# A change to a kernel

A Trainium2 kernel in Tile for eight cores. Each change is traced through the code before it is run; then its result is given, and at the end why.

## The inputs

From the reference program:

~~~python
kernel_name = 'mk_flamingo_gated_d1_seqx_r4_d4dccf'
~~~

The reference program's inputs, by name, type and shape, before any split over the cores:

~~~text
x: bfloat16 [4, 512, 512]
ctx_2048: bfloat16 [4, 1601, 512]
g_xattn: bfloat16 [1]
g_ffn: bfloat16 [1]
L0_ffn_w_gate: bfloat16 [512, 2048]
L0_ffn_w_up: bfloat16 [512, 2048]
L0_ffn_w_down: bfloat16 [2048, 512]
~~~

## The kernel

This version passes the check below.

~~~python
from contextlib import ExitStack
import numpy as np
import ml_dtypes
from concourse import bass, mybir
BF = mybir.dt.bfloat16
F32 = mybir.dt.float32
I32 = mybir.dt.int32
U16 = mybir.dt.uint16
ALU = mybir.AluOpType
ACT = mybir.ActivationFunctionType
ENG = mybir.EngineType
PSUM = bass.MemoryType.PSUM
DEN_LO, DEN_HI = 1e-15, 1e15
SCALE = 1.0 / float(np.sqrt(32.0))
NKC = 13
def input_shard_spec():
    return {
        "x": (("core_a", "core_b"), None, None),
        "ctx_2048": (("core_a", "core_b"), None, None),
    }
def mask_table():
    p = np.arange(128)[:, None]
    pos = np.arange(128)
    tabs = []
    for par in range(2):
        vis = lambda t: (p <= 2 * t[None, :] + par + 1).astype(np.float32)
        m = [np.tile(vis((pos + 32)[:32]), (1, 4)), np.tile(vis((pos - 32)[32:]), (1, 4)), np.tile(vis((pos - 96)[96:]), (1, 4))]
        tabs.append(np.concatenate(m, 1))
    return np.stack(tabs).astype(ml_dtypes.bfloat16)
def tail_mask_table():
    key = np.arange(512)[None, :]
    row = np.arange(128)[:, None]
    return np.stack([np.stack([(key <= 2 * (128 * b + row) + par).astype(np.float32) for b in range(2)])
                     for par in range(2)]).astype(ml_dtypes.bfloat16)
def kernel(tc, ins, outs):
    nc = tc.nc
    x, ctx = ins["x"], ins["ctx_2048"]
    wg, wu, wd = ins["L0_ffn_w_gate"], ins["L0_ffn_w_up"], ins["L0_ffn_w_down"]
    out = outs[0]
    pid = nc.partition_id()
    par = nc.snap(pid % 2)
    table = nc.inline_tensor(mask_table(), name="masks")
    tail_table = nc.inline_tensor(tail_mask_table(), name="tailmasks")
    eye = nc.inline_tensor(np.eye(128, dtype=np.float32).astype(ml_dtypes.bfloat16), name="eye")
    with ExitStack() as es:
        one = es.enter_context(tc.tile_pool(name="one", bufs=1))
        ppool = es.enter_context(tc.tile_pool(name="pp", bufs=4))
        work = es.enter_context(tc.tile_pool(name="work", bufs=2))
        ps3 = es.enter_context(tc.tile_pool(name="ps3", bufs=3, space=PSUM))
        ps1 = es.enter_context(tc.tile_pool(name="ps1", bufs=1, space=PSUM))
        es.enter_context(tc.manual_schedule(engines={ENG.PE, ENG.Activation, ENG.DVE, ENG.SP}))
        xin = one.tile([128, 2, 2, 512], BF, name="xin")
        xv = x.rearrange("o (b p two) d -> p (o b) two d", b=2, two=2)
        C = one.tile([128, NKC, 512], BF, name="C")
        cv = ctx.rearrange("o s d -> (o s) d")
        ident = one.tile([128, 128], BF, name="ident")
        def load_x(eng, b):
            eng.dma_start(out=xin[:, b], in_=xv[:, b])
        def load_c(eng, a, b):
            eng.dma_start(out=C[:, a:b, :], in_=cv[a * 128:b * 128, :].rearrange("(k p) d -> p k d", p=128))
        load_x(nc.sync, 0)
        nc.scalar.dma_start(out=ident[:], in_=eye[:])
        load_c(nc.sync, 0, 2)
        load_c(nc.sync, 2, 4)
        load_c(nc.scalar, 4, 6)
        cst = one.tile([128, 640], BF, name="cst")
        mh = one.tile([128, 1], F32, name="mh")
        nc.gpsimd.memset(mh[:], -0.5)
        zero = one.tile([128, 512], BF, name="zero")
        nc.vector.memset(zero[:], 0.0)
        ones = one.tile([128, 128], BF, name="ones")
        nc.gpsimd.memset(ones[:], 1.0)
        warm2 = one.tile([128, 2], F32, name="warm2")
        nc.scalar.activation(warm2[:], zero[:, 0:2], ACT.Tanh)
        load_c(nc.sync, 6, 8)
        load_c(nc.sync, 8, 10)
        load_c(nc.sync, 10, 12)
        nc.gpsimd.memset(C[64:128, 12, :], 0.0)
        nc.sync.dma_start(out=C[:65, 12, :], in_=cv[1536:1601, :])
        load_x(nc.sync, 1)
        nc.gpsimd.dma_start(out=cst[:], in_=table[:][bass.ds(par, 1)].rearrange("o p f -> (o p) f"))
        gx = one.tile([128, 2], BF, name="gx")
        nc.sync.dma_start(out=gx[:, 0:1], in_=ins["g_xattn"][:].partition_broadcast(128))
        nc.sync.dma_start(out=gx[:, 1:2], in_=ins["g_ffn"][:].partition_broadcast(128))
        Wg = one.tile([128, 4, 2048], BF, name="Wg")
        Wu = one.tile([128, 4, 2048], BF, name="Wu")
        Wd = one.tile([128, 4, 4, 512], BF, name="Wd")
        wgv = wg.rearrange("(k p) i -> p k i", p=128)
        wuv = wu.rearrange("(k p) i -> p k i", p=128)
        wdv = wd.rearrange("(s p c) d -> p s c d", p=128, c=4)
        for s in range(2):
            nc.sync.dma_start(out=Wg[:, 2 * s:2 * s + 2, :], in_=wgv[:, 2 * s:2 * s + 2, :])
            nc.sync.dma_start(out=Wu[:, 2 * s:2 * s + 2, :], in_=wuv[:, 2 * s:2 * s + 2, :])
        for s in range(2):
            nc.sync.dma_start(out=Wd[:, 2 * s:2 * s + 2], in_=wdv[:, 2 * s:2 * s + 2])
        V1 = one.tile([128, NKC, 16, 33], BF, name="V1")
        KT = one.tile([128, 4, NKC * 128], BF, name="KT")
        QT = one.tile([128, 4, 2, 128], BF, name="QT")
        nc.gpsimd.memset(V1[:, 0:12, :, 32:33], 1.0)
        nc.gpsimd.memset(V1[:, 12, :, 32:33], 0.0)
        nc.gpsimd.memset(V1[0:65, 12, :, 32:33], 1.0)
        PZ = [one.tile([128, 2, 4, 128], BF, name=f"PZ{i}") for i in range(2)]
        for z in PZ:
            nc.vector.memset(z[:], 0.0)
        tg = one.tile([128, 2], F32, name="tg")
        def v1_copy(k0, k1):
            nc.gpsimd.tensor_copy(V1[:, k0:k1, :, 0:32], C[:, k0:k1, :].rearrange("p k (h d) -> p k h d", d=32))
        def rsqrt(v, name):
            ve = work.tile([128, 1], F32, name=name + "e")
            nc.vector.tensor_scalar(out=ve[:], in0=v, scalar1=1e-5, scalar2=None, op0=ALU.add)
            r = work.tile([128, 1], F32, name=name + "r")
            rsqrt.last = nc.gpsimd.tensor_tensor(out=r[:], in0=ve[:], in1=mh[:], op=ALU.pow)
            return r
        def ln1(b):
            st = work.tile([128, 6], F32, name="st")
            mv = work.tile([128, 2], F32, name="mv")
            nc.vector.bn_stats(st[:], xin[:, b, bass.ds(par, 1), :].rearrange("p o d -> p (o d)"))
            nc.vector.bn_aggr(mv[:], st[:])
            r = rsqrt(mv[:, 1:2], f"ln1{b}")
            xn = work.tile([128, 512], BF, name="xn")
            nc.vector.tensor_scalar(out=xn[:], in0=xin[:, b, bass.ds(par, 1), :].rearrange("p o d -> p (o d)"), scalar1=mv[:, 0:1], scalar2=r[:, 0:1],
                                    op0=ALU.subtract, op1=ALU.mult)
            return xn
        def q_transposes(xn, pool, tag):
            tp = pool.tile([128, 4, 128], BF, name="tp", tag=tag)
            for k in range(4):
                nc.tensor.transpose(tp[:, k, :], xn[:, k * 128:(k + 1) * 128], ident[:])
            return tp
        def k_transposes(i):
            n = min(2, NKC - 2 * i)
            T = ps1.tile([128, 2, 4, 128], BF, name="T", tag="FAFAFAF"[i])
            for kk in range(n):
                for hc in range(4):
                    nc.tensor.transpose(T[:, kk, hc, :], C[:, 2 * i + kk, hc * 128:(hc + 1) * 128], ident[:])
            return T
        def k_evac(i, T, lo, hi, eng):
            n = min(2, NKC - 2 * i)
            src = T[:, 0:n, lo:hi].rearrange("p k c f -> p c k f")
            dst = KT[:, lo:hi, 2 * i * 128:(2 * i + n) * 128].rearrange("p c (k f) -> p c k f", k=n)
            if eng is nc.scalar:
                nc.scalar.copy(dst, src)
            else:
                eng.tensor_copy(dst, src)
        x1 = [one.tile([128, 512], F32, name=f"x1_{b}") for b in range(2)]
        st2 = [one.tile([128, 4, 6], F32, name=f"st2_{b}") for b in range(2)]
        rc = one.tile([128, 2, 16, 1], F32, name="rc")
        slots = [(b, hc, i) for b in range(2) for hc in range(4) for i in range(10 + 2 * b)]
        rounds = [slots[4 * r:4 * r + 4] for r in range(len(slots) // 4)]
        Ptile, AVtile, jobs = {}, {}, []
        def scores(r):
            S = [ps3.tile([128, 2, 4, 128], F32, name="S", tag="S") for _ in range(2)]
            P = Ptile[r] = ppool.tile([128, 4, 4, 128], BF, name="P")
            for s, (b, hc, k) in enumerate(rounds[r]):
                last = 8 + 2 * b
                parts = ((k, 0, 128, 0),) if k <= last else ((k, 32, 96, 0), (k + 1, 96, 32, 96))
                for kc, q0, n, o in parts:
                    for j in range(4):
                        p = slice(32 * j, 32 * j + 32)
                        nc.tensor.matmul(S[j // 2][:, j % 2, s, o:o + n], KT[p, hc, kc * 128:(kc + 1) * 128], QT[p, hc, b, q0:q0 + n],
                                         start=True, stop=True, skip_group_check=True)
            for i in range(2):
                nc.scalar.activation(P[:, 2 * i:2 * i + 2], S[i][:], ACT.Exp, scale=SCALE)
            for hb, hhc in sorted(set(x[:2] for x in rounds[r])):
                last = 8 + 2 * hb
                plain = [s for s, x in enumerate(rounds[r]) if x[:2] == (hb, hhc) and x[2] < last]
                masked = [s for s, x in enumerate(rounds[r]) if x[:2] == (hb, hhc) and x[2] >= last]
                if plain:
                    jobs.append((2 * r + 1, r, plain, (0, 1)))
                    jobs.append((2 * r + 2, r, plain, (2, 3)))
                if masked:
                    jobs.append((2 * r + 3, r, masked, (0, 1, 2, 3)))
        def masks(r):
            for s, (b, hc, k) in enumerate(rounds[r]):
                if k == 8 + 2 * b:
                    P, z = Ptile[r], PZ[hc % 2]
                    hq = lambda ap: ap.rearrange("p (h q) -> p h q", h=4)
                    pa = P[:, :, s, 0:32]
                    nc.vector.tensor_tensor(out=pa, in0=pa, in1=hq(cst[:, 0:128]), op=ALU.mult)
                    nc.vector.tensor_tensor(out=z[:, 0, :, 32:128], in0=P[:, :, s + 1, 0:96], in1=hq(cst[:, 128:512]), op=ALU.mult)
                    nc.vector.tensor_tensor(out=z[:, 1, :, 96:128], in0=P[:, :, s + 1, 96:128], in1=hq(cst[:, 512:640]), op=ALU.mult)
        def values(t, finish=False):
            closed = False
            while jobs and jobs[0][0] <= t and not (finish and len(jobs[0][3]) < 4):
                _, r, ss, heads = jobs.pop(0)
                b, hc, _ = rounds[r][ss[0]]
                last = 8 + 2 * b
                first = (b, hc) not in AVtile
                if first:
                    AVtile[b, hc] = ps1.tile([128, 4, 33], F32, name="AV", tag="AF"[hc % 2] if b == 0 else "A")
                AV, P, z = AVtile[b, hc], Ptile[r], PZ[hc % 2]
                for s in ss:
                    k = rounds[r][s][2]
                    for kc in (k,) if k <= last else (k, k + 1):
                        for j in heads:
                            lhs = P[:, j, s, :] if kc <= last else z[:, kc - last - 1, j, :]
                            nc.tensor.matmul(AV[:, j, :], lhs, V1[:, kc, hc * 4 + j, :], start=first, stop=(kc == last + 2),
                                             skip_group_check=True)
                            first = False
                if len(heads) == 4:
                    closed = True
                    r = rc[:, b, hc * 4:hc * 4 + 4]
                    nc.vector.reciprocal(r, AV[:, :, 32:33])
                    o1 = work.tile([128, 4, 32], F32, name="o1")
                    nc.vector.tensor_tensor(out=o1[:], in0=AV[:, :, 0:32], in1=r.to_broadcast([128, 4, 32]), op=ALU.mult)
                    sl = slice(hc * 128, (hc + 1) * 128)
                    nc.vector.scalar_tensor_tensor(out=x1[b][:, sl], in0=o1[:].rearrange("p h d -> p (h d)"), scalar=tg[:, 0:1],
                                                   in1=xin[:, b, bass.ds(par, 1), sl].rearrange("p o d -> p (o d)"), op0=ALU.mult, op1=ALU.add)
                    nc.vector.bn_stats(st2[b][:, hc, :], x1[b][:, sl])
            return closed
        def safe_head(b, h, tm, pen):
            hc, j = h // 4, h % 4
            p = slice(32 * j, 32 * j + 32)
            q = QT[p, hc, b, :]
            S = [ps3.tile([128, 2, 512], F32, name="Ssafe", tag="S") for _ in range(2)]
            for i in range(4):
                w = min(512, NKC * 128 - 512 * i)
                nc.tensor.matmul(S[i // 2][:, i % 2, 0:w], q, KT[p, hc, 512 * i:512 * i + w], start=True, stop=True)
            sc = one.tile([128, 1601], F32, name="sc")
            nc.vector.tensor_scalar(out=sc[:, 0:1024], in0=S[0][:].rearrange("p a b -> p (a b)"), scalar1=SCALE, scalar2=None, op0=ALU.mult)
            nc.vector.tensor_scalar(out=sc[:, 1024:1601], in0=S[1][:].rearrange("p a b -> p (a b)")[:, 0:577], scalar1=SCALE, scalar2=None, op0=ALU.mult)
            nc.vector.tensor_tensor(out=sc[:, 1089:1601], in0=sc[:, 1089:1601], in1=tm[:, b], op=ALU.mult)
            nc.vector.tensor_tensor(out=sc[:, 1089:1601], in0=sc[:, 1089:1601], in1=pen[:, b], op=ALU.add)
            mx = work.tile([128, 1], F32, name="mx")
            nc.vector.tensor_reduce(out=mx[:], in_=sc[:], axis=mybir.AxisListType.X, op=ALU.max)
            nm = work.tile([128, 1], F32, name="nm")
            nc.vector.tensor_scalar(out=nm[:], in0=mx[:], scalar1=-1.0, scalar2=None, op0=ALU.mult)
            P = ppool.tile([128, 4, 4, 128], BF, name="P")[:].rearrange("p a b c -> p (a b c)")[:, 0:NKC * 128]
            PT = ppool.tile([128, 4, 4, 128], BF, name="P")[:].rearrange("p a b c -> p (a b) c")
            nc.vector.memset(P[:, 1601:], 0.0)
            nc.scalar.activation(P[:, 0:1601], sc[:], ACT.Exp, bias=nm[:, 0:1])
            for lo, hi in ((0, 8), (8, NKC)):
                T = ps1.tile([128, 8, 128], BF, name="Tsafe", tag="F")
                for k in range(lo, hi):
                    nc.tensor.transpose(T[:, k - lo, :], P[:, k * 128:(k + 1) * 128], ident[:])
                nc.vector.tensor_copy(PT[:, lo:hi], T[:, 0:hi - lo])
            AV = ps1.tile([128, 33], F32, name="AVsafe", tag="A")
            for k in range(NKC):
                nc.tensor.matmul(AV[:], PT[:, k], V1[:, k, h, :], start=(k == 0), stop=(k == NKC - 1))
            r = rc[:, b, h]
            nc.vector.reciprocal(r, AV[:, 32:33])
            o1 = work.tile([128, 32], F32, name="o1s")
            nc.vector.tensor_scalar(out=o1[:], in0=AV[:, 0:32], scalar1=r, scalar2=None, op0=ALU.mult)
            sl = slice(h * 32, (h + 1) * 32)
            nc.vector.scalar_tensor_tensor(out=x1[b][:, sl], in0=o1[:], scalar=tg[:, 0:1],
                                           in1=xin[:, b, bass.ds(par, 1), sl].rearrange("p o d -> p (o d)"), op0=ALU.mult, op1=ALU.add)
            if j == 3:
                nc.vector.bn_stats(st2[b][:, hc, :], x1[b][:, hc * 128:(hc + 1) * 128])
        hT, hs, last_ops = {}, {}, []
        def ffn_stats(b):
            m2 = work.tile([128, 2], F32, name="m2")
            nc.vector.bn_aggr(m2[:], st2[b][:])
            return m2, rsqrt(m2[:, 1:2], "ln2")
        def ffn_in(b, m2, r2):
            h2 = work.tile([128, 512], BF, name="h2")
            nc.vector.tensor_scalar(out=h2[:], in0=x1[b][:], scalar1=m2[:, 0:1], scalar2=r2[:, 0:1],
                                    op0=ALU.subtract, op1=ALU.mult)
            return h2
        def ffn_transpose(b, h2):
            tp = ps1.tile([128, 4, 128], BF, name="tp2", tag="F")
            for k in range(4):
                nc.tensor.transpose(tp[:, k, :], h2[:, k * 128:(k + 1) * 128], ident[:])
            hT[b] = work.tile([128, 4, 128], BF, name="hT")
            nc.vector.tensor_copy(hT[b][:], tp[:])
            hs[b] = [one.tile([128, 4, 128], BF, name=f"hs{b}{s}") for s in range(4)]
        def sparsify(b, s, h, a):
            Q = work.tile([128, 4, 128], BF, name="Q", bufs=3)
            t1 = work.tile([128, 2, 128], BF, name="t1", bufs=3)
            th2 = work.tile([128, 1, 128], BF, name="th2", bufs=3)
            ge = work.tile([128, 4, 128], BF, name="ge", bufs=3)
            tt = nc.vector.tensor_tensor
            eng = nc.vector if s == 3 or (b, s) == (1, 2) else nc.gpsimd
            return [lambda: tt(out=Q[:, 0:4:3, :], in0=a[:, 0:2, :], in1=a[:, 2:4, :], op=ALU.max),
                    lambda: tt(out=Q[:, 1:3, :], in0=a[:, 0:2, :], in1=a[:, 2:4, :], op=ALU.min),
                    lambda: tt(out=t1[:], in0=Q[:, 0:2, :], in1=Q[:, 2:4, :], op=ALU.max),
                    lambda: tt(out=th2[:, 0, :], in0=t1[:, 0, :], in1=t1[:, 1, :], op=ALU.min),
                    lambda: tt(out=ge[:], in0=a[:], in1=th2[:].to_broadcast([128, 4, 128]), op=ALU.is_ge),
                    lambda: eng.tensor_tensor(out=hs[b][s][:], in0=ge[:], in1=h[:], op=ALU.mult)]
        def run(ops):
            for f in ops:
                f()
        def absolute(a, h):
            nc.vector.tensor_scalar(out=a[:].bitcast(U16), in0=h[:].bitcast(U16), scalar1=0x7FFF, scalar2=None, op0=ALU.bitwise_and)
        def gate_up(b, s, wide):
            if wide:
                G = ps3.tile([128, 2, 4, 128], F32, name="Gw", tag="S")[:, 0]
            else:
                G = ps1.tile([128, 4, 128], F32, name="G", tag="F")[:]
            U = ps3.tile([128, 2, 4, 128], F32, name="Uw", tag="S")[:, 0]
            h = work.tile([128, 4, 128], BF, name="h", bufs=3)
            a = work.tile([128, 4, 128], BF, name="a", bufs=3)
            via_act = b == 1 and s < 3
            a1 = work.tile([128, 4, 128], BF if via_act else F32, name="a1b" if via_act else "a1")
            u = work.tile([128, 4, 128], BF, name="u")
            def gate():
                nc.scalar.activation(a1[:], G, ACT.Silu)
            def prod():
                if via_act:
                    nc.scalar.copy(u[:], U)
                    nc.vector.tensor_tensor(out=h[:], in0=a1[:], in1=u[:], op=ALU.mult)
                else:
                    nc.vector.scalar_tensor_tensor(out=h[:], in0=a1[:], scalar=2.0 if b == 0 else 1.0, in1=U, op0=ALU.mult, op1=ALU.mult)
            def mag():
                if b == 0:
                    nc.scalar.activation(a[:], h[:], ACT.Abs)
                else:
                    absolute(a, h)
            def matmuls():
                for ps, W in ((G, Wg), (U, Wu)):
                    for c in range(4):
                        for k in range(4):
                            nc.tensor.matmul(ps[:, c, :], W[:, k, 512 * s + c:512 * s + 512:4], hT[b][:, k, :],
                                             start=(k == 0), stop=(k == 3), skip_group_check=True)
                        yield
            return matmuls(), gate, [prod, mag] + sparsify(b, s, h, a)
        def gate_up_narrow(s, post):
            gu = work.tile([128, 2, 4, 128], BF, name="gu")
            g2 = work.tile([128, 4, 128], BF, name="g2")
            th = work.tile([128, 4, 128], BF, name="th")
            h = work.tile([128, 4, 128], BF, name="h", bufs=3)
            a = work.tile([128, 4, 128], BF, name="a", bufs=3)
            ops = sparsify(0, s, h, a)
            def half(i, F):
                nc.vector.tensor_copy(gu[:, :, 2 * i:2 * i + 2, :], F[:])
                if i == 1:
                    nc.scalar.activation(th[:], gu[:, 0], ACT.Tanh, scale=0.5)
                    nc.gpsimd.tensor_tensor(out=g2[:], in0=gu[:, 0], in1=gu[:, 1], op=ALU.mult)
            def p2():
                nc.vector.scalar_tensor_tensor(out=h[:], in0=th[:], scalar=1.0, in1=g2[:], op0=ALU.add, op1=ALU.mult)
                absolute(a, h)
            def p3():
                for f in ops:
                    f()
            for i in range(2):
                F = ps1.tile([128, 2, 2, 128], F32, name="Fn", tag="F")
                for w, W in enumerate((Wg, Wu)):
                    for c in range(2):
                        for k in range(4):
                            nc.tensor.matmul(F[:, w, c, :], W[:, k, 512 * s + 2 * i + c:512 * s + 512:4], hT[0][:, k, :],
                                             start=(w == 0 and c == 0 and k == 0), stop=(k == 3), skip_group_check=True)
                        if w == 1 and c == 1:
                            post(1, lambda i=i, F=F: half(i, F))
                            if i == 1:
                                post(3, p2)
                                if s == 2:
                                    last_ops.extend(ops)
                                else:
                                    post(4, p3)
                        yield
        def down(b, Y, s, lo, hi):
            for c in range(4):
                nc.tensor.matmul(Y[:, lo:hi], hs[b][s][:, c, :], Wd[:, s, c, lo:hi], start=(s == 0 and c == 0), stop=(s == 3 and c == 3))
        def store(b, every, lo, hi):
            ov = out.rearrange("b (g p two) d -> g p b two d", g=2, two=2)[b]
            src = every.rearrange("p (b t) d -> p b t d", t=2)
            if hi - lo == 512:
                nc.sync.dma_start(out=ov.rearrange("p b t d -> p b (t d)"), in_=src.rearrange("p b t d -> p b (t d)"))
            else:
                for t, eng in enumerate((nc.sync, nc.scalar)):
                    eng.dma_start(out=ov[:, :, t, lo:hi], in_=src[:, :, t, :])
        wp = ps1.tile([128, 512], F32, name="wp", tag="A")
        for i in range(10):
            nc.tensor.matmul(wp[:], zero[:, 0:128], zero[:], start=True, stop=True)
        xn0 = ln1(0)
        ins0 = rsqrt.last.ins
        T = [k_transposes(0), k_transposes(1)]
        k_evac(0, T[0], 0, 1, nc.scalar)
        k_evac(0, T[0], 1, 4, nc.scalar)
        k_evac(1, T[1], 0, 1, nc.vector)
        tp = q_transposes(xn0, ps3, "S")
        nc.vector.tensor_copy(QT[:, 0:1, 0, :], tp[:, 0:1])
        k_evac(1, T[1], 1, 4, nc.scalar)
        scores(0)
        T2 = k_transposes(2)
        T3 = k_transposes(3)
        k_evac(2, T2, 0, 1, nc.vector)
        k_evac(3, T3, 0, 1, nc.vector)
        nc.vector.tensor_copy(QT[:, 1:4, 0, :], tp[:, 1:4])
        k_evac(2, T2, 1, 4, nc.vector)
        k_evac(3, T3, 1, 4, nc.vector)
        with tc.issue_after(ins0):
            for i in range(7):
                v1_copy(2 * i, min(2 * i + 2, NKC))
        n = 2 * len(rounds)
        filler = iter(())
        h2 = {}
        agenda = {}
        now = [0]
        resume = 0
        b1 = lambda t: t > 21
        def post(i, f):
            nonlocal resume
            fs = agenda.setdefault(now[0] + i, [])
            if i == 1:
                fs.insert(0, f)
                resume = now[0] + 2
            else:
                fs.append(f)
        for t in range(n):
            now[0] = t
            if t % 2 == 0 and t >= 2:
                masks(t // 2 - 1)
            for f in agenda.pop(t, []):
                f()
            if t % 2 and t // 2 + 1 < len(rounds):
                scores(t // 2 + 1)
            for i in {1: (4, 5), 4: (6,)}.get(t, ()):
                T[i % 2] = k_transposes(i)
                k_evac(i, T[i % 2], 0, 1, nc.vector)
            for i in {1: (5, 4), 4: (6,)}.get(t, ()):
                k_evac(i, T[i % 2], 1, 4, nc.vector)
            if t < 3:
                continue
            closed = values(t, finish=True)
            if t >= 26:
                for _ in range(2):
                    if t >= resume:
                        next(filler, None)
            if not (closed and b1(t)):
                values(t)
            if 22 <= t <= 23:
                keep = ps1.tile([128, 512], F32, name="keep", tag="F")
                nc.tensor.matmul(keep[:], zero[:, 0:128], zero[:], start=True, stop=True)
            if t == 3:
                nc.scalar.activation(tg[:], gx[:], ACT.Tanh)
                nc.vector.tensor_scalar(out=tg[:, 1:2], in0=tg[:, 1:2], scalar1=0.5, scalar2=None, op0=ALU.mult)
            if t == 7:
                xn1 = ln1(1)
            if t == 14:
                tp = q_transposes(xn1, ps1, "F")
                nc.vector.tensor_copy(QT[:, :, 1, :], tp[:])
            if t == 22:
                h2[0] = ffn_in(0, *ffn_stats(0))
            if t == 25:
                ffn_transpose(0, h2[0])
                def fill0():
                    for s in range(3):
                        yield from gate_up_narrow(s, post)
                filler = fill0()
        rest = [f for t in sorted(agenda) for f in agenda[t]]
        nc.scalar.activation(warm2[:], zero[:, 0:2], ACT.Silu)
        mm, gate, ops3 = gate_up(0, 3, True)
        for _ in range(6):
            next(mm)
        gate()
        masks(len(rounds) - 1)
        rest[0]()
        values(n + 2)
        m2, r2 = ffn_stats(1)
        ok = one.tile([128, 32], F32, name="ok")
        rcf = rc[:].rearrange("p b h o -> p (b h o)")
        nc.vector.tensor_scalar(out=ok[:], in0=rcf, scalar1=1.0 / DEN_HI, scalar2=None, op0=ALU.is_ge)
        ok2 = one.tile([128, 32], BF, name="ok2")
        nc.vector.scalar_tensor_tensor(out=ok2[:], in0=rcf, scalar=1.0 / DEN_LO, in1=ok[:], op0=ALU.is_le, op1=ALU.mult)
        run(last_ops[:2])
        h2[1] = ffn_in(1, m2, r2)
        for _ in mm:
            pass
        Y0 = ps1.tile([128, 512], F32, name="Y0", tag="A")
        down(0, Y0, 0, 0, 512)
        down(0, Y0, 1, 0, 512)
        ffn_transpose(1, h2[1])
        run([f for pair in zip(last_ops[2:], ops3) for f in pair])
        cnt = ps3.tile([128, 32], F32, name="cnt", tag="S")
        nc.tensor.matmul(cnt[:], ones[:], ok2[:], start=True, stop=True)
        tot = one.tile([128, 1], F32, name="tot")
        nc.vector.tensor_reduce(out=tot[:], in_=cnt[:], axis=mybir.AxisListType.X, op=ALU.min)
        mine = one.tile([128, 8], BF, name="mine")
        nc.vector.tensor_scalar(out=mine[:], in0=tot[:].to_broadcast([128, 8]), scalar1=127.5, scalar2=None, op0=ALU.is_lt)
        tg2 = one.tile([128, 1], F32, name="tg2")
        nc.vector.tensor_scalar(out=tg2[:], in0=tg[:, 1:2], scalar1=2.0, scalar2=None, op0=ALU.mult)
        run(ops3[4:])
        pending = []
        def follow(ops):
            nonlocal pending
            run(pending[:-2])
            run([f for pair in zip(ops[:2], pending[-2:]) for f in pair] if pending else ops[:2])
            pending = ops[2:]
        def gu(b, s, wide):
            mm, gate, ops = gate_up(b, s, wide)
            for i, _ in enumerate(mm):
                if i == 3:
                    gate()
            return ops
        follow(gu(1, 0, False))
        mm, gate, ops11 = gate_up(1, 1, True)
        for _ in range(4):
            next(mm)
        gate()
        down(0, Y0, 2, 0, 512)
        for _ in mm:
            pass
        follow(ops11)
        down(0, Y0, 3, 0, 512)
        res0 = one.tile([128, 512], BF, name="res0")
        nc.vector.scalar_tensor_tensor(out=res0[:], in0=Y0[:], scalar=tg[:, 1:2], in1=x1[0][:], op0=ALU.mult, op1=ALU.add)
        every = [one.tile([128, 8, m], BF, name=f"every{i}") for i, m in enumerate((512, 256, 256, 8))]
        with tc.collective(replica_groups=[list(range(8))], shared_outs=[e[:] for e in every], sems=4) as cc:
            def send(i, res):
                inc = cc.remote_dma_broadcast_einops(every[i][:], res, remote_sem=cc.sems[i], repeat="R p f -> S p R f")
                cc.wait_inc(cc.sems[i], inc, acquire=[every[i][:]])
            send(0, res0[:])
            send(3, mine[:])
            store(0, every[0][:], 0, 512)
            for s in range(2, 4):
                follow(gu(1, s, s % 2 == 1))
            run(pending)
            Y1 = [ps1.tile([128, 512], F32, name=f"Y1{i}", tag="AF"[i]) for i in range(2)]
            for q in range(4):
                for i in range(2):
                    down(1, Y1[i], q, 256 * i, 256 * i + 256)
            res1 = one.tile([128, 2, 256], BF, name="res1")
            for i in range(2):
                sl = slice(256 * i, 256 * i + 256)
                nc.vector.scalar_tensor_tensor(out=res1[:, i], in0=Y1[i][:, sl], scalar=tg2[:, 0:1], in1=x1[1][:, sl], op0=ALU.mult, op1=ALU.add)
                send(1 + i, res1[:, i])
                store(1, every[1 + i][:], 256 * i, 256 * i + 256)
        flag = one.tile([1, 1], I32, name="flag")
        nc.vector.tensor_reduce(out=flag[:], in_=every[3][0:1].rearrange("p r o -> p (r o)"),
                                axis=mybir.AxisListType.X, op=ALU.max)
        bad = nc.values_load(flag[0:1, 0:1], min_val=0, max_val=1)
        with tc.If(bad > 0, preferred_fallthrough_block=False):
            tm = one.tile([128, 2, 512], BF, name="tm")
            pen = one.tile([128, 2, 512], F32, name="pen")
            nc.sync.dma_start(out=tm[:], in_=tail_table[:][bass.ds(par, 1)].rearrange("o b p k -> p (o b) k"))
            nc.vector.tensor_scalar(out=pen[:], in0=tm[:], scalar1=10000.0, scalar2=-10000.0, op0=ALU.mult, op1=ALU.add)
            for b in range(2):
                for h in range(16):
                    safe_head(b, h, tm, pen)
                m2, r2 = ffn_stats(b)
                ffn_transpose(b, ffn_in(b, m2, r2))
                for s in range(4):
                    run(gu(b, s, False))
                Y = ps1.tile([128, 512], F32, name="Y", tag="A")
                for s in range(4):
                    down(b, Y, s, 0, 512)
                scale = tg[:, 1:2] if b == 0 else tg2[:, 0:1]
                nc.vector.scalar_tensor_tensor(out=res0[:], in0=Y[:], scalar=scale, in1=x1[b][:], op0=ALU.mult, op1=ALU.add)
                with tc.collective(replica_groups=[list(range(8))], shared_outs=[every[0][:]], sems=1) as cc:
                    inc = cc.remote_dma_broadcast_einops(every[0][:], res0[:], remote_sem=cc.sems[0], repeat="R p f -> S p R f")
                    cc.wait_inc(cc.sems[0], inc, acquire=[every[0][:]])
                store(b, every[0][:], 0, 512)
~~~

## The check

Each version is built for the chip and then run in the instruction-level simulator with its race detector on. The run must end, and the outputs must be finite and agree with the reference within bounds. A version can fail by a data race, a semaphore race, a deadlock, NaN or inf, wrong values, a read of memory that it has not written, or a refusal by the build. The simulator fills memory that was never written with NaN and refuses most reads of bytes that still belong to an earlier tile. Tile gives a tile its slot at its first write; tiles of one tag take their slots in the order in which the code first writes them, while other ready work may be reordered; a deadlock over slots is found when the kernel is built. The race detector takes semaphore waits and drains, with what follows from them, as order. Queue order serves between TensorE's matmuls and transposes, except in the row-tile case below; on another engine it does not order a compute instruction's write after an earlier compute instruction's read, whatever the distance. It also counts as data races, when nothing orders them, two engines on one PSUM bank and 32-partition quadrant, reads included; two matmuls from different row tiles of one tiling mode into one bank and quadrant; and two Pool instructions in which different Q7 cores both read or both write the same 16 partitions, the cores being counted from each operand's start partition. A wait on an engine's compute instruction covers its earlier compute instructions. Most reads of SBUF or PSUM bytes last written under another tensor's name are refused, padding included.

## Change 1, to the kernel above

~~~diff
--- before.py
+++ after.py
@@ -300,7 +300,7 @@
                 else:
                     nc.vector.scalar_tensor_tensor(out=h[:], in0=a1[:], scalar=2.0 if b == 0 else 1.0, in1=U, op0=ALU.mult, op1=ALU.mult)
             def mag():
-                if b == 0:
+                if b == 0 or s < 3:
                     nc.scalar.activation(a[:], h[:], ACT.Abs)
                 else:
                     absolute(a, h)
@@ -401,6 +401,8 @@
                 masks(t // 2 - 1)
             for f in agenda.pop(t, []):
                 f()
+            if t == 21:
+                values(t, finish=True)
             if t % 2 and t // 2 + 1 < len(rounds):
                 scores(t // 2 + 1)
             for i in {1: (4, 5), 4: (6,)}.get(t, ()):
@@ -417,9 +419,9 @@
                         next(filler, None)
             if not (closed and b1(t)):
                 values(t)
-            if 22 <= t <= 23:
-                keep = ps1.tile([128, 512], F32, name="keep", tag="F")
-                nc.tensor.matmul(keep[:], zero[:, 0:128], zero[:], start=True, stop=True)
+            if 18 <= t <= 24:
+                keep = ps1.tile([128, 384], F32, name="keep", tag="A" if t < 22 else "F")
+                nc.tensor.matmul(keep[:], zero[:, 0:128], zero[:, 0:384], start=True, stop=True)
             if t == 3:
                 nc.scalar.activation(tg[:], gx[:], ACT.Tanh)
                 nc.vector.tensor_scalar(out=tg[:, 1:2], in0=tg[:, 1:2], scalar1=0.5, scalar2=None, op0=ALU.mult)
@@ -443,7 +445,6 @@
             next(mm)
         gate()
         masks(len(rounds) - 1)
-        rest[0]()
         values(n + 2)
         m2, r2 = ffn_stats(1)
         ok = one.tile([128, 32], F32, name="ok")
@@ -451,7 +452,7 @@
         nc.vector.tensor_scalar(out=ok[:], in0=rcf, scalar1=1.0 / DEN_HI, scalar2=None, op0=ALU.is_ge)
         ok2 = one.tile([128, 32], BF, name="ok2")
         nc.vector.scalar_tensor_tensor(out=ok2[:], in0=rcf, scalar=1.0 / DEN_LO, in1=ok[:], op0=ALU.is_le, op1=ALU.mult)
-        run(last_ops[:2])
+        rest[0]()
         h2[1] = ffn_in(1, m2, r2)
         for _ in mm:
             pass
@@ -459,7 +460,7 @@
         down(0, Y0, 0, 0, 512)
         down(0, Y0, 1, 0, 512)
         ffn_transpose(1, h2[1])
-        run([f for pair in zip(last_ops[2:], ops3) for f in pair])
+        run([f for pair in zip(last_ops, ops3) for f in pair])
         cnt = ps3.tile([128, 32], F32, name="cnt", tag="S")
         nc.tensor.matmul(cnt[:], ones[:], ok2[:], start=True, stop=True)
         tot = one.tile([128, 1], F32, name="tot")
@@ -468,7 +469,7 @@
         nc.vector.tensor_scalar(out=mine[:], in0=tot[:].to_broadcast([128, 8]), scalar1=127.5, scalar2=None, op0=ALU.is_lt)
         tg2 = one.tile([128, 1], F32, name="tg2")
         nc.vector.tensor_scalar(out=tg2[:], in0=tg[:, 1:2], scalar1=2.0, scalar2=None, op0=ALU.mult)
-        run(ops3[4:])
+        run(ops3[6:])
         pending = []
         def follow(ops):
             nonlocal pending
~~~

### Trace

1. The diff, hunk by hunk.
 - `mag()`: condition `b == 0 or s < 3`. For b=1, s=0..2, `a` (BF, tag `a`, 3 slots) is written by ScalarE `Abs` instead of VectorE `absolute`.
 - Loop: at t=21 an extra `values(t, finish=True)` runs before `scores(11)`. It touches `jobs`, the AV tiles and `rc`, `x1`, `st2`.
 - `keep`: steps 22..23 become 18..24, width 512 becomes 384, and the tag becomes "A" for t<22, else "F". Pool `ps1` has `bufs=1`, so each tag is one slot.
 - Tail: `rest[0]()` moves from before `values(n + 2)` to the place of `run(last_ops[:2])`, which disappears.
 - `zip(last_ops[2:], ops3)` becomes `zip(last_ops, ops3)`, and `run(ops3[4:])` becomes `run(ops3[6:])`.

2. `mag`. ScalarE reads `h` (SBUF, BF) and writes `a` (SBUF, BF), [128, 4, 128] on both sides. `h` is written by `prod` on VectorE just before in code order, so the dependency is tracked. The readers of `a` in `sparsify` come later. The Trainium skill (ScalarE) lists abs among the cheap functions present in every table set, so no wrong table arises. This closes.

3. Rounds, needed for the `keep` hunk. `slots` has 4*10 entries for b=0 and 4*12 for b=1, 88 in all, so 22 rounds and n=44.
 - r7 = hc2 i=8,9 (masked) and hc3 i=0,1.
 - r8 = hc3 i=2..5.
 - r9 = hc3 i=6,7 plain and 8,9 masked.
 - r10 = slots 40..43, which is b=1, hc=0, i=0..3, all plain since last=10.
 - r11 = b=1, hc=0, i=4..7. r12 = i=8,9 plain and 10,11 masked.

4. Due times, from `jobs.append((2 * r + 1, ...))`, `2 * r + 2` and `2 * r + 3`, in queue order:
 - r7: 17 (masked hc2), 15, 16 (hc3).
 - r8: 17, 18. r9: 19, 20, 21 (masked, closes hc3).
 - r10: 21 with heads (0,1), 22 with heads (2,3).
 - r11: 23, 24. r12: 25, 26, 27 (masked).
 `scores(r)` runs at t=2r-1, so r10's jobs are queued at t=19, and r11's at t=21.

5. Early trips, to see whether the queue lags. At t=3 the due jobs 1, 2, 3 are popped. r2 queues 7 (masked), 5, 6; the masked one holds the queue until t=7, when all three and r3's 7 are popped. Nothing is left over. The same pattern at t=17: the `finish` call pops the masked hc2 job, and `values(17)` pops 15, 16 and r8's 17. No lag remains.

6. Which slot does each AV tile use? `tag="AF"[hc % 2] if b == 0 else "A"`: (0,2) is on A, (0,3) on F, every b=1 tile on A. AV(0,2) gets its last matmul and its VectorE reads at t=17. AV(0,3) is opened at t=17 on F.

7. t=18: `values(18)` pops r8's 18, on F. `keep` takes A, and AV(0,2) has no access after t=17, so its release depends only on earlier work. t=19: r9's 19 on F, `keep` on A after the previous `keep`. t=20: `masks(9)`, r9's 20, `keep` on A. These three close.

8. t=21, in code order. No `masks` at odd t; `masks(9)` ran at t=20, so the P and PZ data exist. The new `values(21, finish=True)` sees head job (21, r9, masked) with four heads: the test `finish and len(jobs[0][3]) < 4` is false, so it is popped. AV(0,3) on F is closed by `reciprocal` and the following VectorE reads. The next head is r10's 21 with two heads, where `finish` stops.

9. Still t=21: `scores(11)` runs. The second `closed = values(t, finish=True)` meets r10's two-head job at once and returns False. The line `if not (closed and b1(t))` is then true (also `t > 21` is False at 21), so `values(21)` runs. It pops (21, r10, [0,1,2,3], (0,1)). `first` is true for (1,0), so `AVtile[1, 0] = ps1.tile(... tag=... "A")` is created and written at once by `nc.tensor.matmul(AV[:, j, :], ...)`. The one slot of A now belongs to AV(1,0), after the t=20 `keep`.

10. Then `18 <= t <= 24` holds at t=21, and `tag="A" if t < 22` selects A. `nc.tensor.matmul(keep[:], ...)` is the first write of a new tile on A, so it needs the slot that AV(1,0) holds. Question: is AV(1,0) finished by then? It is not: at t=22 `values(22)` pops r10's heads (2,3) and writes AV(1,0); r11 at 23 and 24, r12 at 25 and 26, and the masked job at 27 all write it, and only then do `reciprocal` and `tensor_tensor` read it.

11. Can TensorE do those writes before the `keep` matmul? `tc.manual_schedule(engines={ENG.PE, ...})` names PE, so its stream follows the code, and the tiles of one tag are first written in code order in any case. The `keep` matmul stands ahead of the t=22 matmuls in the TensorE stream. It waits for the release of AV(1,0), whose release waits on matmuls behind it. That is a cycle, present on every schedule and visible when slots are assigned. Allocation by first write does not help, since AV(1,0)'s first write at t=21 precedes that of `keep`.

12. In the old code the t=21 step ended without a `keep`, and the steps 22 and 23 used F, which AV(0,3) had left. The new F steps 22, 23, 24 likewise find F free, and `ffn_transpose(0, ...)` takes F at t=25 after the last `keep`. Only the t=21 trip is at fault.

13. Width of `keep`: 384 F32 is 1536 bytes, within one 2 KiB bank, and `zero[:, 0:384]` is memset at the start. This closes.

14. Tail hunks. `gate_up` returns `[prod, mag]` plus six, so `ops3` has 8 and `last_ops` 6. `zip(last_ops, ops3)` runs all six of `last_ops` and `ops3[0:6]`; `run(ops3[6:])` runs the last two. `rest[0]` keeps its place ahead of every `last_ops` entry, which read the `h` and `a` it produces. Nothing is run twice or dropped.

15. Weighing. The `mag` change, the reordered closing at t=21 and the tail regrouping hold together. The `keep` on tag A at t=21 sits between the first and the second group of matmuls into AV(1,0), with one slot for the tag. The cycle is certain and met at build time, before any data fault could show. The forecast is a deadlock over slots.

Verdict before the run: it deadlocks (chance of passing: 3 in 100).

### Result

The version deadlocked.

~~~text
concourse.bass_interp.DeadlockException: Deadlock detected!
Tile keep_807 (needed by I-808, InstMatmult from kernel.py::424) is waiting for a slot of tag 'A' of pool 'ps1' (bufs=1); all of that tag's slots are held by AV_798.
If the tiles on a line above must be live at the same time, raise bufs= for their tag or give some of them another tag.
Core 0, ins I-809, InstMatmult from kernel.py::196 deadlocked waiting for instruction I-808, InstMatmult from kernel.py::424 to start in instruction I-809
Core 0, ins I-810, InstMatmult from kernel.py::196 deadlocked waiting for instruction I-809, InstMatmult from kernel.py::196 to start in instruction I-810
Core 0, ins I-811, InstMatmult from kernel.py::196 deadlocked waiting for instruction I-809, InstMatmult from kernel.py::196 to start in instruction I-811
Core 0, ins I-814, InstMatmult from kernel.py::196 deadlocked waiting for instruction I-813, InstMatmult from kernels/tile_own_d
~~~

## Trying a fix

Steps 9 to 11 found this fault: `keep_807` is the t=21 `keep`, `AV_798` is AV(1,0) on tag A, and I-808 waits ahead of AV(1,0)'s later matmuls. At t=21 `keep` needs F, which the early `values` call has just closed.

~~~diff
--- before.py
+++ after.py
@@ -421,5 +421,5 @@
                 values(t)
             if 18 <= t <= 24:
-                keep = ps1.tile([128, 384], F32, name="keep", tag="A" if t < 22 else "F")
+                keep = ps1.tile([128, 384], F32, name="keep", tag="A" if t < 21 else "F")
                 nc.tensor.matmul(keep[:], zero[:, 0:128], zero[:, 0:384], start=True, stop=True)
             if t == 3:
~~~

At t=18 to 20 A lies between AV(0,2) and AV(1,0), so `keep` fits there. At t=21 it takes F and waits only for VectorE reads of AV(0,3), all issued earlier in the code, so no cycle forms. F then carries four `keep` tiles before `ffn_transpose` at t=25. The remaining risk is a hidden fault in the regrouped tail or in `Abs`; its slots of `h`, `a` and S recount cleanly. Chance of passing: 93 in 100.

The patched version passed the check.

The run confirms that sending the t=21 `keep` to F removes the cycle and that no further fault shows in this check; it was not run on a chip. The patch cures the fault and keeps all seven `keep` trips. It gives up A in one of them: that matmul, and TensorE work behind it, now waits for the VectorE reads of AV(0,3). The `Abs` and tail hunks were not run alone.

## Why change 1 failed

The deciding rule comes from the message: a tile's first write waits while all slots of its tag are held, and `ps1` has `bufs=1`. Before the change no `keep` used A: the two trips 22 and 23 used F, after AV(0,3) had closed and before `ffn_transpose`, so nothing stood between AV(1,0)'s first and last matmuls on its own tag.

On a chip. The build stops while the instructions are being ordered, so no program exists and nothing reaches a chip.

The trace in hindsight. The forecast was right, and steps 9 to 11 decided it. The patched version keeps the `mag` change, the F steps and the tail regrouping, and its pass agrees with steps 2, 12 and 14 for this check. At its F step at t=21, AV(0,3) has been closed by the early call of step 8; without that call the later `values(t, finish=True)` of the same trip would close it, still ahead of `keep`.

To carry over. When a filler tile is given the tag of a one-slot PSUM pool over a range of loop trips, find where each accumulator of that tag is first written and where it is last used, and check that no filler tile is first written between the two. A filler before the first write or after the last use is safe from this cycle.
